# A change to a kernel

A Trainium2 kernel in Tile for eight cores. Each change is traced through the code before it is run; then its result is given, and at the end why.

## The inputs

From the reference program:

~~~python
kernel_name = 'mk_xattn_ffn_d1_seqx_r4_45e52d'
~~~

The reference program's inputs, by name, type and shape, before any split over the cores:

~~~text
x: bfloat16 [16, 112, 1024]
ctx_4096: bfloat16 [16, 375, 1024]
L0_xattn_wq: bfloat16 [1024, 1024]
L0_xattn_wk: bfloat16 [256, 1024]
L0_xattn_wv: bfloat16 [256, 1024]
L0_xattn_wo: bfloat16 [1024, 1024]
L0_xattn_ln_w: bfloat16 [1024]
L0_ffn_weight: bfloat16 [1024, 1024]
L0_ffn_bias: bfloat16 [1024]
L0_ffn_gate_w: bfloat16 [8, 1024]
L0_ffn_in_channel_scale: bfloat16 [8, 1024]
L0_ffn_out_channel_scale: bfloat16 [8, 1024]
~~~

## The kernel

This version passes the check below.

~~~python
import concourse.bass as bass
import concourse.tile as tile
from concourse import mybir
from concourse.masks import make_identity
BF = mybir.dt.bfloat16
F32 = mybir.dt.float32
ACT = mybir.ActivationFunctionType
ALU = mybir.AluOpType
AX = mybir.AxisListType
R8 = ("core_a", "core_b", "hbm")
def input_shard_spec():
    return {
        "x": (R8, None, None),
        "ctx_4096": (R8, None, None),
    }
def kernel(tc, ins, outs):
    nc = tc.nc
    out = outs[0]
    NB, Q, S, D = 2, 112, 375, 1024
    KT, ST = 8, 3
    SK = 125
    SCALE = 1.0 / (32.0 ** 0.5)
    x_d, c_d = ins["x"], ins["ctx_4096"]
    from contextlib import ExitStack
    with ExitStack() as es:
        sb = es.enter_context(tc.sbuf_pool(name="sb", bufs=1))
        wk = es.enter_context(tc.sbuf_pool(name="wk", bufs=2))
        rb_p = es.enter_context(tc.sbuf_pool(name="rb", bufs=1))
        pa = es.enter_context(tc.psum_pool(name="pa", bufs=2))
        ps = es.enter_context(tc.psum_pool(name="ps", bufs=3))
        es.enter_context(tc.manual_schedule(engines={mybir.EngineType.PE, mybir.EngineType.Activation, mybir.EngineType.DVE}))
        cflat = c_d.rearrange("b s d -> (b s) d")
        SP = 384
        COFF = [0, NB * S - SP]
        CSH = [0, S - (NB * S - SP)]
        cT = [sb.tile([128, KT, SP], BF, name=f"cT{b}") for b in range(NB)]
        wkT = sb.tile([128, KT, 256], BF, name="wkT")
        wvT = sb.tile([128, KT, 256], BF, name="wvT")
        wqN_t = rb_p.tile([128, 2, KT, 512], BF, tag="A", name="wqN")
        wqT_t = rb_p.tile([128, 2, KT, 512], BF, tag="B", name="wqT")
        woT = [sb.tile([128, KT, 512], BF, name=f"woT{h}") for h in range(2)]
        wfT = [sb.tile([128, KT, 512], BF, name=f"wfT{h}") for h in range(2)]
        x_sb = sb.tile([Q, NB, D], BF, name="x_sb")
        lnr = sb.tile([KT, 128], BF, name="lnr")
        gw = sb.tile([8, D], BF, name="gw")
        ics = sb.tile([8, D], BF, name="ics")
        ocs = sb.tile([8, D], BF, name="ocs")
        bias = sb.tile([Q, D], BF, name="bias")
        def ldT(eng, dst, src):
            eng.dma_start_transpose(out=dst, in_=src)
        wq_d, wk_d = ins["L0_xattn_wq"], ins["L0_xattn_wk"]
        ldT(nc.sync, wkT[:, 0:4, :], wk_d[:, 0:512])
        ldT(nc.sync, cT[0][:, 0:4, :], cflat[COFF[0]:COFF[0] + SP, 0:512])
        ldT(nc.sync, wkT[:, 4:8, :], wk_d[:, 512:1024])
        nc.sync.dma_start(out=x_sb[:], in_=x_d.rearrange("b q d -> q b d"))
        ldT(nc.sync, cT[0][:, 4:8, :], cflat[COFF[0]:COFF[0] + SP, 512:1024])
        ldT(nc.sync, wvT[:], ins["L0_xattn_wv"][:, :])
        for h in range(2):
            for c in range(2):
                ldT(nc.sync, wqN_t[:, h, c * 4:c * 4 + 4, :], wq_d[h * 512:h * 512 + 512, c * 512:c * 512 + 512])
        ldT(nc.sync, cT[1][:], cflat[COFF[1]:COFF[1] + SP, :])
        for h in range(2):
            ldT(nc.sync, wfT[h][:], ins["L0_ffn_weight"][h * 512:(h + 1) * 512, :])
        for h in range(2):
            ldT(nc.sync, woT[h][:], ins["L0_xattn_wo"][h * 512:(h + 1) * 512, :])
        junk = sb.tile([128, 512], BF, name="junk")
        nc.vector.memset(junk[:], 0.0)
        ones = sb.tile([128, 32], BF, name="ones")
        nc.vector.memset(ones[:], 1.0)
        ident = sb.tile([128, 128], BF, name="ident")
        make_identity(nc, ident[:])
        nc.gpsimd.dma_start(out=lnr[:], in_=ins["L0_xattn_ln_w"].rearrange("(k p) -> k p", p=128))
        for late in (gw, ics, ocs, bias):
            nc.gpsimd.tensor_copy(late[0:1, 0:1], wqN_t[0:1, 1, 3, 0:1])
        nc.gpsimd.dma_start(out=gw[:], in_=ins["L0_ffn_gate_w"][:, :])
        nc.gpsimd.dma_start(out=ics[:], in_=ins["L0_ffn_in_channel_scale"][:, :])
        nc.gpsimd.dma_start(out=ocs[:], in_=ins["L0_ffn_out_channel_scale"][:, :])
        nc.gpsimd.dma_start(out=bias[:], in_=ins["L0_ffn_bias"][:].unsqueeze(0).to_broadcast([Q, D]))
        nc.scalar.preload_act_table_set("natural_log_exp_and_others")
        def warm(n, cols=512):
            pw = ps.tile([128, 512], F32, tag="sc", name="pw")
            for _ in range(n):
                nc.tensor.matmul(pw[:, :cols], lhsT=junk[:, 0:128], rhs=junk[:, :cols], start=True, stop=True)
        kT = sb.tile([128, 2, NB, S], BF, name="kT")
        v_sb = sb.tile([SK, NB * ST, 256], BF, name="v_sb")
        xnT = sb.tile([128, KT, NB, Q], BF, name="xnT")
        qT = sb.tile([128, 2, NB, 4, Q], BF, name="qT")
        attnT = sb.tile([128, NB, 8, Q], BF, name="attnT")
        gwT = sb.tile([128, KT, 8], BF, name="gwT")
        lnwf = sb.tile([128, KT], F32, name="lnwf")
        mine = [sb.tile([Q, D], BF, name=f"mine{b}") for b in range(NB)]
        def kmm(pk, b, gh, ks):
            for k in ks:
                nc.tensor.matmul(pk[:], lhsT=wkT[:, k, gh * 128:(gh + 1) * 128], rhs=cT[b][:, k, CSH[b]:CSH[b] + S],
                                 start=(k == 0), stop=(k == KT - 1))
        def kproj(b, gh):
            pk = pa.tile([128, S], F32, tag="pa")
            kmm(pk, b, gh, range(KT))
            nc.vector.tensor_copy(kT[:, gh, b, :], pk[:])
        def vproj(b, t, eng=None):
            c0 = CSH[b] + t * SK
            pv_ = pa.tile([SK, 256], F32, tag="pa")
            for k in range(KT):
                nc.tensor.matmul(pv_[:], lhsT=cT[b][:, k, c0:c0 + SK], rhs=wvT[:, k, :],
                                 start=(k == 0), stop=(k == KT - 1))
            if eng == "a":
                nc.scalar.copy(v_sb[:, b * ST + t, :], pv_[:])
            else:
                nc.vector.tensor_copy(v_sb[:, b * ST + t, :], pv_[:])
        def mean_rstd(srcs, mul, eps):
            st = wk.tile([Q, 2, 6], F32, tag="st")
            for h in range(2):
                nc.vector.bn_stats(st[:, h, :], srcs[h])
            mv = wk.tile([Q, 2], F32, tag="mv")
            nc.vector.bn_aggr(mv[:], st[:].rearrange("p a b -> p (a b)"))
            rs = wk.tile([Q, 1], F32, tag="rs")
            nc.vector.tensor_scalar(rs[:], mv[:, 1:2], mul, eps, ALU.mult, ALU.add)
            nc.scalar.activation(rs[:], rs[:], ACT.Ln)
            nc.scalar.activation(rs[:], rs[:], ACT.Exp, scale=-0.5)
            return mv, rs
        def xstats():
            mv = wk.tile([Q, NB, 2], F32, tag="mvx")
            for b in range(NB):
                st_ = wk.tile([Q, 2, 6], F32, tag="st")
                for h in range(2):
                    nc.vector.bn_stats(st_[:, h, :], x_sb[:, b, h * 512:(h + 1) * 512])
                nc.vector.bn_aggr(mv[:, b, :], st_[:].rearrange("p a b -> p (a b)"))
            rs = wk.tile([Q, NB], F32, tag="rsx")
            nc.vector.tensor_scalar(rs[:], mv[:, :, 1], 1.0 + 1e-5, 1e-10, ALU.mult, ALU.add)
            nc.scalar.activation(rs[:], rs[:], ACT.Ln)
            nc.scalar.activation(rs[:], rs[:], ACT.Exp, scale=-0.5)
            return mv, rs
        def xnorm(b, mv, rs):
            xn = wk.tile([Q, D], BF, tag="xn")
            nc.vector.tensor_scalar(xn[:], x_sb[:, b, :], mv[:, b, 0:1], rs[:, b:b + 1], ALU.subtract, ALU.mult)
            return xn
        def xtr(b, xn):
            pt = pa.tile([128, KT, 128], BF, tag="pa")
            for k in range(KT):
                nc.tensor.transpose(pt[:, k, :Q], xn[:, k * 128:(k + 1) * 128], ident[:Q, :Q])
            if b == 1:
                nc.scalar.copy(xnT[:, :, b, :], pt[:, :, :Q])
            else:
                nc.vector.tensor_copy(xnT[:, :, b, :], pt[:, :, :Q])
        def permute(gh, k, eng):
            o = wqT_t[:, gh, k, :].rearrange("p (r g d) -> p g r d", r=4, g=4)
            i = wqN_t[:, gh, k, :].rearrange("p (g r d) -> p g r d", r=4, g=4)
            if eng == "a":
                nc.scalar.activation(o, i, ACT.Copy, scale=lnwf[:, k:k + 1])
            else:
                nc.vector.tensor_scalar(o, i, lnwf[:, k:k + 1], None, ALU.mult)
        def qmm(dst, gh, r, ks):
            for k in ks:
                nc.tensor.matmul(dst, lhsT=wqT_t[:, gh, k, r * 128:r * 128 + 128], rhs=xnT[:, k],
                                 start=(k == 0), stop=(k == KT - 1))
        def qproj1(gh, r):
            pq = pa.tile([128, NB, Q], F32, tag="pa")
            qmm(pq[:], gh, r, range(KT))
            nc.vector.tensor_copy(qT[:, gh, :, r, :], pq[:])
        eTs = {}
        def score(b, gh, t):
            if (b, gh) not in eTs:
                eTs[b, gh] = wk.tile([SK, ST, 4, 4, Q], BF, tag="eT", name=f"eT{b}{gh}")
            eT = eTs[b, gh]
            scs = [ps.tile([SK, 2, 512], F32, tag="sc", name="sc") for _ in range(2)]
            for g in range(4):
                pr = slice(g * 32, g * 32 + 32)
                nc.tensor.matmul(scs[g // 2][:, g % 2, :4 * Q], lhsT=kT[pr, gh, b, t * SK:(t + 1) * SK],
                                 rhs=qT[pr, gh, b].rearrange("p r q -> p (r q)"), start=True, stop=True)
            for g2 in range(2):
                nc.scalar.activation(eT[:, t, g2 * 2:g2 * 2 + 2].rearrange("p g r q -> p g (r q)"),
                                     scs[g2][:, :, :4 * Q], ACT.Exp, scale=SCALE)
        def pv(b, gh, g2, late=False):
            eT = eTs[b, gh]
            if late:
                po = ps.tile([128, 2, 2 * Q], F32, tag="sc", name="po")
            else:
                po = pa.tile([128, 2, 2 * Q], F32, tag="pa", name="po")
            for t in range(ST):
                for r in range(4):
                    pr = slice(r * 32, r * 32 + 32)
                    nc.tensor.matmul(po[pr, 1, :], lhsT=ones[:SK, :], rhs=eT[:, t, 2 * g2:2 * g2 + 2, r, :],
                                     start=(t == 0), stop=(t == ST - 1), tile_position=(0, r * 32))
            for g in (2 * g2, 2 * g2 + 1):
                for t in range(ST):
                    for r in range(4):
                        pr = slice(r * 32, r * 32 + 32)
                        vc = (gh * 4 + g) * 32
                        nc.tensor.matmul(po[pr, 0, (g % 2) * Q:(g % 2 + 1) * Q], lhsT=v_sb[:, b * ST + t, vc:vc + 32], rhs=eT[:, t, g, r, :],
                                         start=(t == 0), stop=(t == ST - 1), tile_position=(0, r * 32))
            pos[b, gh, g2] = po
        pos = {}
        def pvn(b, gh, g2s):
            W = {}
            for g2 in g2s:
                po = pos[b, gh, g2]
                dT = wk.tile([128, 7, 32], F32, tag="dT", name="dT")
                nc.vector.transpose(dT[:].rearrange("p a b -> p (a b)"), po[:, 1, :])
                W[g2] = (po, dT)
            for g2 in g2s:
                po, dT = W[g2]
                rc = wk.tile([128, 7], F32, tag="rc", name="rc")
                nc.vector.reciprocal(rc[:], dT[:, :, 0])
                W[g2] = (po, dT, rc)
            for g2 in g2s:
                po, dT, rc = W[g2]
                nc.vector.tensor_copy(dT[:], rc[:].unsqueeze(2).to_broadcast([128, 7, 32]))
            for g2 in g2s:
                po, dT, rc = W[g2]
                rr = wk.tile([128, 2 * Q], F32, tag="rr", name="rr")
                nc.vector.transpose(rr[:], dT[:].rearrange("p a b -> p (a b)"))
                W[g2] = (po, rr)
            for g2 in g2s:
                po, rr = W[g2]
                g0 = gh * 4 + g2 * 2
                nc.vector.tensor_tensor(attnT[:, b, g0:g0 + 2, :].rearrange("p g q -> p (g q)"), po[:, 0, :], rr[:], ALU.mult)
        def pvn_act(b, gh, g2):
            po = pos[b, gh, g2]
            rr = wk.tile([128, 2 * Q], F32, tag="rr", name="rr")
            nc.scalar.activation(rr[:], po[:, 1, :], ACT.Ln)
            nc.scalar.activation(rr[:], rr[:], ACT.Exp, scale=-1.0)
            g0 = gh * 4 + g2 * 2
            nc.vector.tensor_tensor(attnT[:, b, g0:g0 + 2, :].rearrange("p g q -> p (g q)"), po[:, 0, :], rr[:], ALU.mult)
        def sign_act(h, k, n):
            nc.scalar.activation(wfT[h][:, k:k + n, :], wfT[h][:, k:k + n, :], ACT.Sign)
        def sign_cmp(eng, h, k, n):
            w = wfT[h][:, k:k + n, :]
            ng = wk.tile([128, n, 512], BF, tag="ng" + eng, name="ng")
            e = nc.vector if eng == "v" else nc.gpsimd
            e.tensor_scalar(ng[:], w, 0.0, None, ALU.is_lt)
            e.tensor_scalar(w, w, 0.0, None, ALU.is_gt)
            e.tensor_tensor(w, w, ng[:], ALU.subtract)
        def gates():
            pt = pa.tile([128, KT, 8], BF, tag="pa", name="pt")
            for k in range(KT):
                nc.tensor.transpose(pt[:, k, :], gw[:, k * 128:(k + 1) * 128], ident[:8, :8])
            nc.vector.tensor_copy(gwT[:], pt[:])
        def omm(pp, b, h, ts):
            for t in ts:
                nc.tensor.matmul(pp, lhsT=attnT[:, b, t, :], rhs=woT[h][:, t, :],
                                 start=(t == 0), stop=(t == KT - 1))
        def oadd(pp, x1, b, h):
            hs = slice(h * 512, h * 512 + 512)
            nc.vector.tensor_tensor(x1[:, hs], pp, x_sb[:, b, hs], ALU.add)
        def new_x1(b):
            return wk.tile([Q, D], F32, tag="x1", name=f"x1_{b}")
        def new_pp():
            return pa.tile([Q, 512], F32, tag="pa", name="pp")[:]
        st = [dict() for _ in range(NB)]
        def ln_st(b, x1, h):
            d = st[b]
            if h == 0:
                d["st"] = wk.tile([Q, 2, 6], F32, tag="st", name="st")
            nc.vector.bn_stats(d["st"][:, h, :], x1[:, h * 512:(h + 1) * 512])
        def ln_rs(b):
            d = st[b]
            d["mv"] = wk.tile([Q, 2], F32, tag="mv", name="mv")
            nc.vector.bn_aggr(d["mv"][:], d["st"][:].rearrange("p a b -> p (a b)"))
            d["rs"] = wk.tile([Q, 1], F32, tag="rs", name="rs")
            nc.vector.tensor_scalar(d["rs"][:], d["mv"][:, 1:2], 1.0, 1e-5, ALU.mult, ALU.add)
        def ln_act(b):
            d = st[b]
            nc.scalar.activation(d["rs"][:], d["rs"][:], ACT.Ln)
            nc.scalar.activation(d["rs"][:], d["rs"][:], ACT.Exp, scale=-0.5)
        def ln_xf(b, x1):
            d = st[b]
            d["xf"] = wk.tile([Q, D], BF, tag="xf", name="xf")
            nc.vector.tensor_scalar(d["xf"][:], x1[:], d["mv"][:, 0:1], d["rs"][:], ALU.subtract, ALU.mult)
            d["x1b"] = wk.tile([Q, D], F32, tag="x1b", name="x1b")
            nc.gpsimd.tensor_tensor(d["x1b"][:], x1[:], bias[:], ALU.add)
        def ffn_tr(b):
            d = st[b]
            pt = ps.tile([128, KT, 128], BF, tag="sc", name="pt")
            for k in range(KT):
                nc.tensor.transpose(pt[:, k, :Q], d["xf"][:, k * 128:(k + 1) * 128], ident[:Q, :Q])
            d["xfT"] = wk.tile([128, KT, Q], BF, tag="xfT", name="xfT")
            nc.vector.tensor_copy(d["xfT"][:], pt[:, :, :Q])
        def ffn_gate(b):
            d = st[b]
            pl = ps.tile([Q, 8], F32, tag="sc", name="pl")
            for k in range(KT):
                nc.tensor.matmul(pl[:], lhsT=d["xfT"][:, k, :], rhs=gwT[:, k, :], start=(k == 0), stop=(k == KT - 1))
            nm = wk.tile([Q, 1], F32, tag="nm", name="nm")
            nc.vector.tensor_reduce(nm[:], pl[:], AX.X, ALU.max, negate=True)
            rt = wk.tile([Q, 8], F32, tag="rt", name="rt")
            sm = wk.tile([Q, 1], F32, tag="sm", name="sm")
            nc.scalar.activation(rt[:], pl[:], ACT.Exp, bias=nm[:], accum_out=sm[:])
            nc.vector.reciprocal(sm[:], sm[:])
            d["rb"] = wk.tile([Q, 8], BF, tag="rb", name="rb")
            nc.vector.tensor_scalar(d["rb"][:], rt[:], sm[:], None, ALU.mult)
        def ffn_rt(b):
            d = st[b]
            pt = ps.tile([8, Q], BF, tag="sc", name="ptr")
            nc.tensor.transpose(pt[:], d["rb"][:], ident[:Q, :Q])
            d["rT"] = wk.tile([8, Q], BF, tag="rT", name="rT")
            nc.vector.tensor_copy(d["rT"][:], pt[:])
        def ffn_scale(b):
            d = st[b]
            d["gT"] = wk.tile([128, KT, Q], BF, tag="gT", name="gT")
            pi = ps.tile([128, 2, 512], F32, tag="sc", name="pi")
            for h in range(2):
                for k in range(4):
                    kk = h * 4 + k
                    nc.tensor.matmul(pi[:, h, k * Q:(k + 1) * Q], lhsT=ics[:, kk * 128:(kk + 1) * 128], rhs=d["rT"][:], start=True, stop=True)
                nc.vector.tensor_tensor(d["gT"][:, h * 4:h * 4 + 4, :].rearrange("p k q -> p (k q)"), pi[:, h, :4 * Q],
                                        d["xfT"][:, h * 4:h * 4 + 4, :].rearrange("p k q -> p (k q)"), ALU.mult)
            pz = ps.tile([Q, 2, 512], F32, tag="sc", name="pz")
            for h in range(2):
                nc.tensor.matmul(pz[:, h, :], lhsT=d["rT"][:], rhs=ocs[:, h * 512:(h + 1) * 512], start=True, stop=True)
            d["osc"] = wk.tile([Q, 2, 512], F32, tag="osc", name="osc")
            nc.scalar.copy(d["osc"][:], pz[:])
        def ffn_mm(b, h, ks=range(KT)):
            d = st[b]
            hs = slice(h * 512, h * 512 + 512)
            if ks[0] == 0:
                d["py"] = pa.tile([Q, 512], F32, tag="pa", name="py")
            py = d["py"]
            for k in ks:
                nc.tensor.matmul(py[:], lhsT=d["gT"][:, k, :], rhs=wfT[h][:, k, :], start=(k == 0), stop=(k == KT - 1))
            if ks[-1] != KT - 1:
                return
            ym = wk.tile([Q, 512], F32, tag="ym", name="ym")
            nc.vector.tensor_tensor(ym[:], py[:], d["osc"][:, h, :], ALU.mult)
            nc.vector.tensor_tensor(mine[b][:, hs], ym[:], d["x1b"][:, hs], ALU.add)
        every = [None, None]
        ov = out.rearrange("(r b) q d -> b q r d", b=NB)
        def gather(b):
            every[b] = rb_p.tile([Q, 8, D], BF, tag="AB"[b], name=f"every{b}")
            with tc.collective(replica_groups=[list(range(8))], shared_outs=[every[b][:]], sems=1) as cc:
                (recv,) = cc.sems
                inc = cc.remote_dma_broadcast_einops(every[b][:], mine[b][:], remote_sem=recv, repeat="R p f -> S p R f")
                cc.wait_inc(recv, inc, acquire=[every[b][:]])
            nc.sync.dma_start(out=ov[b], in_=every[b][:])
        warm(8)
        pks = [pa.tile([128, S], F32, tag="pa", name=f"pk{gh}") for gh in range(2)]
        for gh in range(2):
            kmm(pks[gh], 0, gh, range(0, 4))
        warm(10)
        mvx, rsx = xstats()
        for gh in range(2):
            kmm(pks[gh], 0, gh, range(4, 8))
            nc.vector.tensor_copy(kT[:, gh, 0, :], pks[gh][:])
        xn0 = xnorm(0, mvx, rsx)
        xn1 = xnorm(1, mvx, rsx)
        pt = pa.tile([128, KT], BF, tag="pa", name="ptl")
        nc.tensor.transpose(pt[:], lnr[:], ident[:KT, :KT])
        nc.vector.tensor_copy(lnwf[:], pt[:])
        warm(2)
        vproj(0, 0, "a")
        for k in range(2):
            permute(0, k, "v")
        xtr(0, xn0)
        xtr(1, xn1)
        vproj(0, 1, "a")
        for k in range(2, 4):
            permute(0, k, "v")
        pqs = [ps.tile([128, 2, 512], F32, tag="sc", name=f"pq{i}") for i in range(2)]
        for k in range(4):
            for r in range(4):
                qmm(pqs[r // 2][:, r % 2, :NB * Q], 0, r, [k])
        for k in range(4, KT):
            permute(0, k, "vavv"[k - 4])
        for r in range(4):
            for k in range(4, KT):
                qmm(pqs[r // 2][:, r % 2, :NB * Q], 0, r, [k])
        for i in range(2):
            o = qT[:, 0, :, 2 * i:2 * i + 2, :].rearrange("p b r q -> p r b q")
            i_ = pqs[i][:, :, :NB * Q].rearrange("p r (b q) -> p r b q", b=NB)
            if i == 0:
                nc.vector.tensor_copy(o, i_)
            else:
                nc.scalar.copy(o, i_)
        x1s = [None, None]
        def o0(h):
            def f():
                if h == 0:
                    x1s[0] = new_x1(0)
                pp = new_pp()
                omm(pp, 0, h, range(KT))
                oadd(pp, x1s[0], 0, h)
                ln_st(0, x1s[0], h)
                if h == 1:
                    ln_rs(0)
            return f
        L = lambda f, *a: (lambda: f(*a))
        def perm1():
            for k in range(KT):
                permute(1, k, "v")
        def sg(eng, *ix):
            def f():
                for i in ix:
                    if eng == "a":
                        sign_act(i // 4, (i % 4) * 2, 2)
                    else:
                        sign_cmp(eng, i // 4, (i % 4) * 2, 2)
            return f
        def P(b, gh, g2):
            def f():
                pv(b, gh, g2)
                if b == 0:
                    pvn(b, gh, [g2])
            return f
        def lnx():
            ln_act(0)
            ln_xf(0, x1s[0])
        fills = {
            0: [perm1, L(vproj, 0, 2)], 1: [L(qproj1, 1, 0), L(qproj1, 1, 1)], 2: [L(qproj1, 1, 2), L(qproj1, 1, 3)],
            3: [gates, L(kproj, 1, 0), sg("v", 0, 1), sg("a", 2)], 4: [L(kproj, 1, 1), P(0, 0, 0), sg("a", 3)], 5: [P(0, 0, 1)],
            6: [L(vproj, 1, 0), P(0, 1, 0), sg("a", 4), sg("g", 6, 7)], 7: [L(vproj, 1, 1), P(0, 1, 1)], 8: [o0(0), sg("a", 5)],
            9: [o0(1)], 10: [L(vproj, 1, 2), lnx, P(1, 0, 0)], 11: [P(1, 0, 1)],
        }
        for n in range(12):
            score(n // 6, (n // 3) % 2, n % 3)
            for f in fills.get(n, []):
                f()
        pvn_act(1, 0, 0)
        pvn_act(1, 0, 1)
        ffn_tr(0)
        warm(3)
        pv(1, 1, 0, True)
        pv(1, 1, 1, True)
        pvn_act(1, 1, 0)
        pvn_act(1, 1, 1)
        ffn_gate(0)
        x1 = new_x1(1)
        pp2 = [new_pp(), new_pp()]
        for h in range(2):
            omm(pp2[h], 1, h, range(0, 4))
        ffn_rt(0)
        warm(1)
        ffn_scale(0)
        for h in range(2):
            omm(pp2[h], 1, h, range(4, 8))
            oadd(pp2[h], x1, 1, h)
            ln_st(1, x1, h)
        ln_rs(1)
        ln_act(1)
        ln_xf(1, x1)
        ffn_mm(0, 0)
        ffn_mm(0, 1, range(0, 4))
        ffn_tr(1)
        ffn_mm(0, 1, range(4, 8))
        gather(0)
        ffn_gate(1)
        warm(3)
        ffn_rt(1)
        warm(3)
        ffn_scale(1)
        ffn_mm(1, 0)
        ffn_mm(1, 1)
        gather(1)
~~~

## The check

Each version is built for the chip and then run in the instruction-level simulator with its race detector on. The run must end, and the outputs must be finite and agree with the reference within bounds. A version can fail by a data race, a semaphore race, a deadlock, NaN or inf, wrong values, a read of memory that it has not written, or a refusal by the build. The simulator fills memory that was never written with NaN and refuses most reads of bytes that still belong to an earlier tile. Tile gives a tile its slot at its first write; tiles of one tag take their slots in the order in which the code first writes them, while other ready work may be reordered; a deadlock over slots is found when the kernel is built. The race detector takes semaphore waits and drains, with what follows from them, as order. Queue order serves between TensorE's matmuls and transposes, except in the row-tile case below; on another engine it does not order a compute instruction's write after an earlier compute instruction's read, whatever the distance. It also counts as data races, when nothing orders them, two engines on one PSUM bank and 32-partition quadrant, reads included; two matmuls from different row tiles of one tiling mode into one bank and quadrant; and two Pool instructions in which different Q7 cores both read or both write the same 16 partitions, the cores being counted from each operand's start partition. A wait on an engine's compute instruction covers its earlier compute instructions. Most reads of SBUF or PSUM bytes last written under another tensor's name are refused, padding included.

## Change 1, to the kernel above

~~~diff
--- before.py
+++ after.py
@@ -190,35 +190,101 @@
                                          start=(t == 0), stop=(t == ST - 1), tile_position=(0, r * 32))
             pos[b, gh, g2] = po
         pos = {}
-        def pvn(b, gh, g2s):
-            W = {}
-            for g2 in g2s:
-                po = pos[b, gh, g2]
-                dT = wk.tile([128, 7, 32], F32, tag="dT", name="dT")
-                nc.vector.transpose(dT[:].rearrange("p a b -> p (a b)"), po[:, 1, :])
-                W[g2] = (po, dT)
-            for g2 in g2s:
-                po, dT = W[g2]
-                rc = wk.tile([128, 7], F32, tag="rc", name="rc")
-                nc.vector.reciprocal(rc[:], dT[:, :, 0])
-                W[g2] = (po, dT, rc)
-            for g2 in g2s:
-                po, dT, rc = W[g2]
-                nc.vector.tensor_copy(dT[:], rc[:].unsqueeze(2).to_broadcast([128, 7, 32]))
-            for g2 in g2s:
-                po, dT, rc = W[g2]
-                rr = wk.tile([128, 2 * Q], F32, tag="rr", name="rr")
-                nc.vector.transpose(rr[:], dT[:].rearrange("p a b -> p (a b)"))
-                W[g2] = (po, rr)
-            for g2 in g2s:
-                po, rr = W[g2]
-                g0 = gh * 4 + g2 * 2
-                nc.vector.tensor_tensor(attnT[:, b, g0:g0 + 2, :].rearrange("p g q -> p (g q)"), po[:, 0, :], rr[:], ALU.mult)
+        fbs = {}
+        chk = sb.tile([128, 8], F32, name="chk")
+        fin_cnt = sb.tile([128, 2 * Q], BF, name="fin_cnt")
+        nc.gpsimd.memset(fin_cnt[:], 0.0)
+        flag = sb.tile([1, 1], mybir.dt.int32, name="flag")
+        def guard_flag():
+            good = wk.tile([128, 8], BF, tag="good", name="good")
+            nc.vector.tensor_scalar(good[:], chk[:], 1e15, None, ALU.is_lt)
+            pc = ps.tile([1, 8 + 2 * Q], F32, tag="sc", name="pc")
+            nc.tensor.matmul(pc[:, 0:8], lhsT=ones[:, 0:1], rhs=good[:], start=True, stop=True)
+            nc.tensor.matmul(pc[:, 8:], lhsT=ones[:, 0:1], rhs=fin_cnt[:], start=True, stop=True)
+            cnt = wk.tile([1, 1], F32, tag="cnt", name="cnt")
+            nc.vector.tensor_reduce(cnt[:], pc[:], AX.X, ALU.add)
+            nc.vector.tensor_scalar(flag[:], cnt[:], 8 * 128 * (1 + 2 * Q) - 0.5, None, ALU.is_lt)
+        def exact_attention():
+            an = fbs["an"].rearrange("q (a g r d) -> q a g r d", a=2, g=4, r=4)
+            kv = v_sb[:].rearrange("p (b t) (h c) -> p b t h c", b=NB, h=2)
+            with tc.For_i(0, NB, 1) as b:
+                bs = bass.ds(b, 1)
+                with tc.For_i(0, 2, 1) as gh:
+                    hs = bass.ds(gh, 1)
+                    ks = fbs["ks"]
+                    nc.vector.tensor_copy(ks[:, :S], kT[:, hs, bs, :].rearrange("p a b s -> p (a b s)"))
+                    with tc.For_i(0, 4, 1) as r:
+                        rs = bass.ds(r, 1)
+                        qs = fbs["qs"]
+                        nc.vector.tensor_copy(qs[:], qT[:, hs, bs, rs, :].rearrange("p a b c q -> p (a b c q)"))
+                        for g in range(4):
+                            pr = slice(g * 32, g * 32 + 32)
+                            sc = ps.tile([Q, 512], F32, tag="sc", name="sc")
+                            nc.tensor.matmul(sc[:, :S], lhsT=qs[pr, :], rhs=ks[pr, :S], start=True, stop=True)
+                            nm = wk.tile([Q, 1], F32, tag="nm", name="nm")
+                            nc.vector.tensor_reduce(nm[:], sc[:, :S], AX.X, ALU.max)
+                            nc.vector.tensor_scalar(nm[:], nm[:], -SCALE, None, ALU.mult)
+                            p = fbs["p"]
+                            sm = wk.tile([Q, 1], F32, tag="sm", name="sm")
+                            nc.scalar.activation(p[:, :S], sc[:, :S], ACT.Exp, bias=nm[:], scale=SCALE, accum_out=sm[:])
+                            nc.vector.reciprocal(sm[:], sm[:])
+                            nc.vector.tensor_scalar(p[:, :S], p[:, :S], sm[:], None, ALU.mult)
+                            pt = ps.tile([SK, ST, 128], BF, tag="sc", name="pt")
+                            for t in range(ST):
+                                nc.tensor.transpose(pt[:, t, :Q], p[:, t * SK:(t + 1) * SK], ident[:Q, :Q])
+                            pT = fbs["pT"].rearrange("s (t q) -> s t q", t=ST)
+                            nc.vector.tensor_copy(pT[:], pt[:, :, :Q])
+                            po = ps.tile([Q, 32], F32, tag="sc", name="po")
+                            for t in range(ST):
+                                nc.tensor.matmul(po[:], lhsT=pT[:, t, :], rhs=kv[:, bs, t, hs, g * 32:g * 32 + 32].rearrange("p a b c -> p (a b c)"),
+                                                 start=(t == 0), stop=(t == ST - 1))
+                            nc.vector.tensor_copy(an[:, hs, g, rs, :].rearrange("p a b c -> p (a b c)"), po[:])
+                pt = ps.tile([128, KT, 128], BF, tag="sc", name="pt")
+                af = fbs["an"]
+                for k in range(KT):
+                    nc.tensor.transpose(pt[:, k, :Q], af[:, k * 128:(k + 1) * 128], ident[:Q, :Q])
+                nc.vector.tensor_copy(attnT[:, bs, :, :].rearrange("p a k q -> p (a k) q"), pt[:, :, :Q])
+        def exact_redo():
+            fa = wk.tile([128, ST * 16 * Q], BF, tag="eT", name="fa")
+            fb = wk.tile([128, ST * 8 * Q], F32, tag="eT", name="fb")
+            o = 0
+            for nme, n, w in (("an", Q, D), ("ks", 128, S + 1), ("qs", 128, Q), ("p", Q, S + 1), ("pT", SK, ST * Q), ("xf", Q, D), ("xfT", 128, KT * Q)):
+                fbs[nme] = fa[0:n, o:o + w]
+                o += w
+            fbs["x1b"] = fb[0:Q, D:2 * D]
+            exact_attention()
+            x1c = fb[0:Q, 0:D]
+            keep = [dict(d) for d in st]
+            for b in range(NB):
+                for h in range(2):
+                    pp = new_pp()
+                    omm(pp, b, h, range(KT))
+                    oadd(pp, x1c, b, h)
+                    ln_st(b, x1c, h)
+                ln_rs(b)
+                ln_act(b)
+                ln_xf(b, x1c)
+                ffn_tr(b)
+                if b == 0:
+                    ffn_gate(b)
+                    ffn_rt(b)
+                    ffn_scale(b)
+                    fin = [ffn_mm(b, h) for h in range(2)]
+                else:
+                    nc.vector.tensor_copy(keep[b]["xfT"][:], st[b]["xfT"][:])
+                    nc.gpsimd.tensor_copy(keep[b]["x1b"][:], st[b]["x1b"][:])
+            for b in range(NB):
+                st[b].update(keep[b])
+            fbs.clear()
         def pvn_act(b, gh, g2):
             po = pos[b, gh, g2]
             rr = wk.tile([128, 2 * Q], F32, tag="rr", name="rr")
             nc.scalar.activation(rr[:], po[:, 1, :], ACT.Ln)
-            nc.scalar.activation(rr[:], rr[:], ACT.Exp, scale=-1.0)
+            n = (b * 2 + gh) * 2 + g2
+            nc.scalar.activation(rr[:], rr[:], ACT.Exp, scale=-1.0, accum_out=chk[:, n:n + 1])
+            ind = wk.tile([128, 2 * Q], BF, tag="ind", name="ind")
+            nc.gpsimd.tensor_scalar(ind[:], rr[:], 1e-15, None, ALU.is_gt)
+            nc.gpsimd.tensor_tensor(fin_cnt[:], fin_cnt[:], ind[:], ALU.add)
             g0 = gh * 4 + g2 * 2
             nc.vector.tensor_tensor(attnT[:, b, g0:g0 + 2, :].rearrange("p g q -> p (g q)"), po[:, 0, :], rr[:], ALU.mult)
         def sign_act(h, k, n):
@@ -264,16 +330,16 @@
             nc.scalar.activation(d["rs"][:], d["rs"][:], ACT.Exp, scale=-0.5)
         def ln_xf(b, x1):
             d = st[b]
-            d["xf"] = wk.tile([Q, D], BF, tag="xf", name="xf")
+            d["xf"] = fbs["xf"] if fbs else wk.tile([Q, D], BF, tag="xf", name="xf")
             nc.vector.tensor_scalar(d["xf"][:], x1[:], d["mv"][:, 0:1], d["rs"][:], ALU.subtract, ALU.mult)
-            d["x1b"] = wk.tile([Q, D], F32, tag="x1b", name="x1b")
+            d["x1b"] = fbs["x1b"] if fbs else wk.tile([Q, D], F32, tag="x1b", name="x1b")
             nc.gpsimd.tensor_tensor(d["x1b"][:], x1[:], bias[:], ALU.add)
         def ffn_tr(b):
             d = st[b]
             pt = ps.tile([128, KT, 128], BF, tag="sc", name="pt")
             for k in range(KT):
                 nc.tensor.transpose(pt[:, k, :Q], d["xf"][:, k * 128:(k + 1) * 128], ident[:Q, :Q])
-            d["xfT"] = wk.tile([128, KT, Q], BF, tag="xfT", name="xfT")
+            d["xfT"] = fbs["xfT"].rearrange("p (k q) -> p k q", k=KT) if fbs else wk.tile([128, KT, Q], BF, tag="xfT", name="xfT")
             nc.vector.tensor_copy(d["xfT"][:], pt[:, :, :Q])
         def ffn_gate(b):
             d = st[b]
@@ -397,8 +463,7 @@
         def P(b, gh, g2):
             def f():
                 pv(b, gh, g2)
-                if b == 0:
-                    pvn(b, gh, [g2])
+                pvn_act(b, gh, g2)
             return f
         def lnx():
             ln_act(0)
@@ -407,7 +472,7 @@
             0: [perm1, L(vproj, 0, 2)], 1: [L(qproj1, 1, 0), L(qproj1, 1, 1)], 2: [L(qproj1, 1, 2), L(qproj1, 1, 3)],
             3: [gates, L(kproj, 1, 0), sg("v", 0, 1), sg("a", 2)], 4: [L(kproj, 1, 1), P(0, 0, 0), sg("a", 3)], 5: [P(0, 0, 1)],
             6: [L(vproj, 1, 0), P(0, 1, 0), sg("a", 4), sg("g", 6, 7)], 7: [L(vproj, 1, 1), P(0, 1, 1)], 8: [o0(0), sg("a", 5)],
-            9: [o0(1)], 10: [L(vproj, 1, 2), lnx, P(1, 0, 0)], 11: [P(1, 0, 1)],
+            9: [o0(1)], 10: [L(vproj, 1, 2), lnx, L(pv, 1, 0, 0)], 11: [L(pv, 1, 0, 1)],
         }
         for n in range(12):
             score(n // 6, (n // 3) % 2, n % 3)
@@ -429,6 +494,7 @@
         ffn_rt(0)
         warm(1)
         ffn_scale(0)
+        guard_flag()
         for h in range(2):
             omm(pp2[h], 1, h, range(4, 8))
             oadd(pp2[h], x1, 1, h)
@@ -436,10 +502,13 @@
         ln_rs(1)
         ln_act(1)
         ln_xf(1, x1)
+        fv = nc.values_load(flag[0:1, 0:1], min_val=0, max_val=1)
         ffn_mm(0, 0)
         ffn_mm(0, 1, range(0, 4))
         ffn_tr(1)
         ffn_mm(0, 1, range(4, 8))
+        with tc.If(fv > 0):
+            exact_redo()
         gather(0)
         ffn_gate(1)
         warm(3)
~~~

### Trace

1. Hunks in order.
   - `pvn` goes, with tags `dT` and `rc`. New are `fbs`, `chk` [128,8] F32, `fin_cnt` [128,224] BF (Pool memset) and `flag` [1,1] int32.
   - `guard_flag` adds tags `good` and `cnt`, and one `sc` PSUM tile `pc`.
   - `exact_attention` holds three nested `For_i` loops. `exact_redo` takes two tiles under tag `eT`.
   - `pvn_act` gains `accum_out=chk[:, n:n+1]`, tag `ind` and two Pool instructions.
   - `ln_xf` and `ffn_tr` take views from `fbs` when it is filled.
   - `P` calls `pvn_act`; fills 10 and 11 call `pv` alone.
   - `guard_flag()` follows `ffn_scale(0)`. `values_load` follows `ln_xf(1, x1)`. `tc.If(fv > 0)` stands before `gather(0)`.

2. Removed `pvn`. Its DVE transposes read `po[:, 1, :]`, then DVE read `po[:, 0, :]`. Now ScalarE reads `po[:, 1, :]` with Ln, writes `rr`, and DVE multiplies. Is that a bank clash? `po` is 2*224*4 = 1792 bytes, one bank, and the Trainium skill's PSUM page says two engines on one bank and quadrant collide, reads included. The DVE multiply reads `rr`, which the second activation writes. That activation is after Ln on ScalarE, and a wait on an engine's compute instruction covers its earlier compute instructions. ScalarE and DVE are therefore separated, and the matmuls into `po[:, 1, :]` precede Ln by the data dependency, those into `po[:, 0, :]` because Tile serializes a same-bank pair of two engines within a tile.

3. Coverage of `pvn_act`. `P` runs (0,0,0), (0,0,1), (0,1,0), (0,1,1) in fills 4 to 7. After the score loop come (1,0,0), (1,0,1), then (1,1,0), (1,1,1). With `n = (b * 2 + gh) * 2 + g2`, columns 0 to 7 of `chk` are each written once, all before `guard_flag()`. No column is read unwritten.

4. Slots in the main path. `rr` has two slots and now also a Pool reader. The third `rr` must wait for Pool's `is_gt` on the first. Could Pool be waiting on something ScalarE has yet to do? The Pool work nearby is `sg("g", 6, 7)`, which needs weights already loaded by DMA, and the additions to `fin_cnt`, which need earlier `rr` tiles. The `x1b` addition of `ln_xf(0)` needs x1 and `bias`. None needs a later ScalarE instruction than the one blocked, so no cycle forms. `ind` has two slots with writer and reader on Pool.

5. Pool legality. `rr`, `ind` and `fin_cnt` are SBUF tiles, all starting at partition 0 over 128 partitions. Core k thus serves the same 16 partitions in each operand, and the rule about different Q7 cores is not met. The memset under the name `fin_cnt` precedes the first addition. The in-place additions and the reuse of `ind` are dependencies that Tile tracks and covers with semaphores. The count reaches at most 8, exact in bf16.

6. `guard_flag` numbers. `pc` is [1, 232] F32 = 928 bytes, one bank. The first matmul writes columns 0 to 7, the second columns 8 to 231, both with `start=True`. Does the second clear the first? The PSUM page of the Trainium skill says `first_mm` clears bits, not data, so columns 0 to 7 keep their values and no accumulation follows. All 232 columns are written before the reduce. The sum is 1024 + 8*128*224 = 230400 when all is good; the threshold is 8*128*225 - 0.5 = 230399.5. The sum is an exact fp32 integer, so `flag` is 0. A denominator sum of order hundreds gives `rr` near 1e-3, above 1e-15, and row sums far below 1e15. The branch is not expected to be taken on these inputs, but it is built.

7. Engines for the new operands: DVE reads `pc` from PSUM as its only tensor input, and writes `cnt` F32 and `flag` int32 in SBUF. `values_load` reads `flag` after its only writer.

8. Inside the branch, space. `eT` is 3*16*112*2 = 10752 bytes. `fa` is 5376 bf16 = 10752 bytes, `fb` 2688 F32 = 10752 bytes, so the tag does not grow. The widths in `fa` are 1024+376+112+376+336+1024+896 = 4144, within 5376. `fb` is used up to column 2048 of 2688. The other SBUF growth is small, and `dT` leaves.

9. Slots of the branch. Do `fa` and `fb` wait on a holder that is released only after the branch? The two prior `eT` tiles are (1,0) and (1,1); their last readers are the `pv` matmuls before the branch. The tags `st`, `mv`, `rs`, `nm`, `rt`, `sm`, `rb`, `rT`, `gT`, `osc`, `ym`, `sc` and `pa` hold no tile that is read after the `If`. Tiles that are read afterwards, `st[1]["xfT"]` and `st[1]["x1b"]`, have tags from which the branch allocates nothing, because `fbs` is filled. No slot cycle.

10. Loops by hand. At b=0, gh=0, r=0, g=0: `ks[:, :375]` and `qs` are written, then rows 0..31 of each give `sc` [112,375]. Softmax goes into `p[:, :375]`; three transposes of 125 columns fill `pt[:, t, :112]`; `pT` is copied; three matmuls with K=125 give `po` [112,32]. At g=2, rows 64..95 serve both operands. The last trip is b=1, gh=1, r=3, g=3, with `kv` columns 96..127 of head group 1, inside 128. Each g uses three `sc` tiles of three slots; a slot is reused after its readers, so different row tiles do not meet in one bank unordered.

11. Layout: `an` column block k = gh*4+g holds (r, d) as r*32+d, and its transpose lands on attnT partition r*32+d of chunk k, the layout that `pv` writes. The padding columns of `ks` and `p` are never read. `fa` is called outside the loops and first written by `ks` inside them; `an` is complete when the transposes read it, since both gh trips precede. How the builder treats a first write inside a loop is not in the printed lines, so no fault can rest on it.

12. Redo tail. `keep` is copied after `ffn_tr(1)` and `ln_xf(1, x1)`, so `keep[1]["xfT"]` and `["x1b"]` exist. For b=0 `mine[0]` is rewritten; for b=1 the kept tiles are overwritten, then `st` is restored and `fbs` cleared. `gather(0)` follows the `If` and depends on `mine[0]` either way. No collective stands inside the branch, so cores with differing flags cannot strand one another.

13. Weighing. Values match on the main path, since the Ln/Exp reciprocal already served batch 1. The riskiest new access is the Pool read of `rr` with the DVE multiply and slot reuse beside it; tile tracking of `rr` closes it, and the data path through `rr` closes the ScalarE and DVE reads of `po`. What remains is builder risk in the dynamic loops within the `If`. The forecast is a pass.

Verdict before the run: it passes the check (chance of passing: 70 in 100).

### Result

The version passed the check.

## Why change 1 passed

A near version deadlocked:

~~~text
concourse.bass_interp.DeadlockException: Deadlock detected!
Tile pT_1147 (needed by I-1093, BassTileLoopBlock from kernel.py::209) is waiting for a slot of tag 'xfT' of pool 'wk' (bufs=2); only 1 of that tag's slots is held (by xfT_1082), but this control-flow block can't start until as many are free as its body uses.
If the tiles on a line above must be live at the same time, raise bufs= for their tag or give some of them another tag.
Core 0 deadlocked waiting for tile slot pT_1147 (space=SB, bytes=229376, tag=Some("xfT_wk_98")) in instruction I-1093
[cut]
~~~

From that version to this one (the hunks that bear on the fault; 5 others are left out):

~~~diff
--- before.py
+++ after.py
@@ -191,4 +191,5 @@
             pos[b, gh, g2] = po
         pos = {}
+        fbs = {}
         chk = sb.tile([128, 8], F32, name="chk")
         fin_cnt = sb.tile([128, 2 * Q], BF, name="fin_cnt")
@@ -205,5 +206,5 @@
             nc.vector.tensor_scalar(flag[:], cnt[:], 8 * 128 * (1 + 2 * Q) - 0.5, None, ALU.is_lt)
         def exact_attention():
-            an = wk.tile([Q, 2, 4, 4, 32], BF, tag="xn", name="an")
+            an = fbs["an"].rearrange("q (a g r d) -> q a g r d", a=2, g=4, r=4)
             kv = v_sb[:].rearrange("p (b t) (h c) -> p b t h c", b=NB, h=2)
             with tc.For_i(0, NB, 1) as b:
@@ -268,4 +276,5 @@
             for b in range(NB):
                 st[b].update(keep[b])
+            fbs.clear()
         def pvn_act(b, gh, g2):
             po = pos[b, gh, g2]
~~~

The easiest place to break was slot supply for the redo branch. The near version gave the branch's `pT` a slot of tag `xfT`, one of whose tiles outlives the branch. `st[1]["xfT"]`, written by `ffn_tr(1)` before the `If`, is read by `ffn_gate(1)` after it, so one of the two slots stays held. The message states the rule: a control-flow block "can't start until as many are free as its body uses". It counts one held slot, by `xfT_1082`, and still refuses. So the body needed more than the one free; likely because `g` is unrolled in Python and each trip asked for a `pT`.

This version takes `pT`, `an`, `ks`, `qs`, `p`, and the redo's `xf`, `xfT`, `x1b` and `x1c` as views of `fa` and `fb`. The lines are `fa = wk.tile([128, ST * 16 * Q], BF, tag="eT", name="fa")`, the `fb` line after it, and `fbs["xfT"]... if fbs else`. Tag `eT` has two slots, and its last earlier tiles, (1,0) and (1,1), end with `pv` matmuls issued before the `If`. Both slots can therefore come free. The views fit: 4144 of 5376 elements in `fa`, 2048 of 2688 in `fb`.

On a chip. No chip run of this version is shown, and a pass in the simulator leaves that open.

The trace in hindsight. The forecast was right. Step 9 decided it: no tag the branch allocates from holds a tile read after it, and `eT` is drained.

Step 4 is false in "None needs a later ScalarE instruction than the one blocked": the `x1b` addition of `ln_xf(0)` needs x1, which needs all of `attnT` for batch 0 and so the fourth `rr`, written by ScalarE after the third. Its conclusion stands, because the third `rr` waits only for readers of the first, and these need no later `rr`. The trace's sums recount correctly: 4144, 230400, 230399.5.

Step 9 did not test how many slots a block must find free, the near version's rule; the pass settles that. Step 11's doubt about a first write inside a loop is settled too. The trace expected `flag` 0; if that held, the redo was built but its values were not run.

To carry over. When a conditional or loop block allocates tiles, count per tag the slots its body uses against those left free by tiles that are read after the block.
